# A change to a kernel

A Trainium2 kernel in raw Bass for eight cores. Each change is traced through the code before it is run; then its result is given, and at the end why.

## The inputs

The reference program's inputs, by name, type and shape, before any split over the cores:

~~~text
L0_attn_x: float32 [8, 2048, 1024]
L0_attn_time_decay: float32 [1024]
L0_attn_time_first: float32 [1024]
L0_attn_time_mix_k: float32 [1, 1, 1024]
L0_attn_time_mix_v: float32 [1, 1, 1024]
L0_attn_time_mix_r: float32 [1, 1, 1024]
L0_attn_W_k: float32 [1024, 1024]
L0_attn_W_v: float32 [1024, 1024]
L0_attn_W_r: float32 [1024, 1024]
L0_attn_W_o: float32 [1024, 1024]
L0_ffn_wqkv: float32 [2, 1024, 1536]
L0_ffn_q_scale: float32 [2, 64]
L0_ffn_k_scale: float32 [2, 64]
L0_ffn_wo: float32 [2, 512, 1024]
L0_ffn_ln_g: float32 [2, 1024]
L0_ffn_ln_b: float32 [2, 1024]
L0_ffn_w1: float32 [2, 1024, 5460]
L0_ffn_b1: float32 [2, 5460]
L0_ffn_w2: float32 [2, 2730, 1024]
L0_ffn_b2: float32 [2, 1024]
~~~

## The kernel

This version passes the check below. Parts that the changes do not touch are left out, as marked.

~~~python
import math
import numpy as np
from contextlib import ExitStack
import concourse.bass as bass
import concourse.mybir as mybir
from concourse.bass_utils import run_bass_kernel_spmd
F32 = mybir.dt.float32
BF16 = mybir.dt.bfloat16
AF = mybir.ActivationFunctionType
ALU = mybir.AluOpType
AX = mybir.AxisListType
T = 2048
D = 1024
CH = 8
NCORES = 8
HEADS = 8
DH = 64
INNER = 512
HID = 2730
NJ = 22
NSLOT = 44
WIN = 512
FT = 512
NF = T // FT
NT = T // 128
# ... lines 26 to 31 stand in the diff
    base = (2.0 * i + 0.4 * 64.0) / (1.4 * 64.0)
    t = np.arange(T, dtype=np.float64)
    ang = t[:, None] * inv_freq[None, :]
    power = (t - T // 2) / float(WIN // 2)
    scl = base[None, :] ** power[:, None]
    cos = np.cos(ang)
    sin = np.sin(ang)
    def mk(tabc, tabs):
        cs = np.concatenate([tabc, tabc], 1)
        sn = np.concatenate([-tabs, tabs], 1)
        return cs, sn
    csq, snq = mk(cos * scl * 8.0, sin * scl * 8.0)
    csk, snk = mk(cos / scl, sin / scl)
    rot = np.concatenate([csq, csk, snq, snk], 1)
    rot = np.ascontiguousarray(rot, np.float32)
    cbf = {}
    segsbf = []
    def addbf(name, arr):
        cbf[name] = np.asarray(arr, np.float32)
        segsbf.append(name)
    addbf("ident", np.eye(128, dtype=np.float32))
    a = np.arange(128)[:, None]
    j = np.arange(128)[None, :]
    addbf("maskA", np.where(j >= a, 0.0, NEG))
    addbf("maskB", np.where(j <= a, 0.0, NEG))
    resident = ["ident", "maskA", "maskB"]
    return cbf, segsbf, rot, resident
def _pack(cdict, order):
    offs = {}
    cols = 0
    for nm in order:
        a = cdict[nm].reshape(128, -1)
        offs[nm] = (cols, a.shape[1])
# ... lines 65 to 73 left out
        self.sem = sem
# ... lines 75 to 82 left out
    def at(self, *name):
        return self.table.get(name, 1) if self.dry else self.table[name]
# ... lines 85 to 91 left out
def build(nc):
    dt = lambda nm, shp, k=None: (nc.dram_tensor(nm, shp, F32, kind=k)
                                  if k else nc.dram_tensor(nm, shp, F32)).ap()
    x_h = dt("x", [T, D], "ExternalInput")
    out_h = dt("out", [T, D], "ExternalOutput")
# ... lines 97 to 102 left out
    wkT_h = dt("wkT", [D, D], "ExternalInput")
    wvT_h = dt("wvT", [D, D], "ExternalInput")
    wrT_h = dt("wrT", [D, D], "ExternalInput")
    woT_h = dt("woT", [D, D], "ExternalInput")
    wqkv_h = dt("wqkv", [2, D, 1536], "ExternalInput")
    wof_h = dt("wof", [2, INNER, D], "ExternalInput")
    w1i_h = dt("w1i", [2, D, NSLOT * 128], "ExternalInput")
    w2p_h = dt("w2p", [2, NJ * 128, D], "ExternalInput")
    x1_h = nc.dram_tensor("x1", [T, D], BF16).ap()
    ya_h = dt("ya", [T + 1, D])
    yb_h = dt("yb", [T + 1, D])
    b2r_h = dt("b2r", [2, D], "ExternalInput")
    es = ExitStack()
    with es:
        sem = lambda nm: es.enter_context(nc.semaphore(nm))
        pe_done, dve_done, act_done, pool_done = (
            Done(sem("pe_done")), Done(sem("dve_done")),
            Done(sem("act_done")), Done(sem("pool_done")))
        ENGINES = (pe_done, dve_done, act_done, pool_done)
        smw_in, cbf_in, zero_out = sem("smw_in"), sem("cbf_in"), sem("zero_out")
# ... lines 123 to 132 left out
        ya_out = [[sem(f"ya{l}{k}_out") for k in range(3)] for l in range(2)]
# ... lines 134 to 155 left out
        WK = fsb("WK", [128, CH, D], BF16)
        WV = fsb("WV", [128, CH, D], BF16)
        WR = fsb("WR", [128, CH, D], BF16)
        WO = fsb("WO", [128, CH, D], BF16)
        XA = fsb("XA", [128, 2, D], F32)
        XB = fsb("XB", [128, 2, D], F32)
        HT = fsb("HT", [128, 2, D], BF16)
        H = fsb("H", [128, 2, CH, FT + 2], BF16)
        DX = fsb("DX", [128, CH, FT], BF16)
        XK = fsb("XK", [128, CH, FT], BF16)
        XV = fsb("XV", [128, CH, FT], BF16)
        XR = fsb("XR", [128, CH, FT], BF16)
        WKVR = fsb("WKVR", [128, 2, CH, FT], BF16)
# ... lines 169 to 173 left out
        SG = fsb("SG", [128, 2, 2, FT], BF16)
        RG = fsb("RG", [128, 2, 2, FT], BF16)
        VT = fsb("VT", [128, 2, 2, FT], BF16)
        BB = fsb("BB", [128, 2, FT + 2], BF16)
        AA = fsb("AA", [128, 2, FT + 2], BF16)
        UN = fsb("UN", [128, 2, FT], BF16)
        QD = fsb("QD", [128, 2, FT], F32)
        RQ = fsb("RQ", [128, 2, FT], BF16)
        Z = fsb("Z", [128, 2, D], F32)
        X1T = fsb("X1T", [128, 2, D], BF16)
        CPP = fsb("CPP", [128, CH], F32)
        CBB = fsb("CBB", [128, CH], BF16)
        CAA = fsb("CAA", [128, CH], BF16)
        NU = fsb("NU", [128, CH], F32)
        TM = fsb("TM", [128, 3, CH], F32)
        BS1 = fsb("BS1", [128, 12], F32)
        BS2 = fsb("BS2", [128, 12], F32)
        MV1 = fsb("MV1", [128, NT, 4], F32)
        MV2 = fsb("MV2", [128, 2, 4], F32)
        MV3 = fsb("MV3", [128, 2, 4], F32)
        ZJ = fsb("ZJ", [128, D], BF16)
        PK = front.enter_context(nc.psum_tensor("pk", [128, 2048], F32))
        PR = front.enter_context(nc.psum_tensor("pr", [128, 1024], F32))
        PO = front.enter_context(nc.psum_tensor("po", [128, 1024], F32))
        front.close()
        class Attn:
            def __init__(self, l):
                pa = ExitStack()
                asb = lambda nm, shp, dty: pa.enter_context(
                    nc.sbuf_tensor(nm + f"_l{l}", shp, dty))
                self.WQKV = asb("WQKV", [128, CH, 1536], BF16)
                asb("W1HOLE", [128, 32768], BF16)
                self.WOF = asb("WOF", [128, 4, D], BF16)
# ... lines 207 to 229 stand in the diff
                pa.close()
            def bank(self, b):
                return self.PS[:, 512 * b:512 * b + 512]
            def slot(self, hp):
                return 1536 if hp == 3 else 0
            def score(self, hp):
                return self.PS[:, self.slot(hp):self.slot(hp) + 1280]
            def spare(self, hp):
                o = self.slot(hp) + 1280
                return self.PS[:, o:o + 256].bitcast(BF16)
            def qkv(self, n, i):
                return self.bank(i if n == 0 else 3 + i)
            def wo(self, half):
                return self.bank(3 + half)
            def hqt(self, n):
                return self.bank((2, 5, 7)[n]).bitcast(BF16)
            def qkt(self):
                return self.bank(5).bitcast(BF16)
            def ptr(self):
                return self.bank(6).bitcast(BF16)
            def o(self):
                return self.bank(7)
        class Ffn:
            def __init__(self, l):
                pb = ExitStack()
                bsb = lambda nm, shp, dty: pb.enter_context(
                    nc.sbuf_tensor(nm + f"_l{l}", shp, dty))
                self.W1G = [None] * 6
                for g in (4, 5, 0, 1, 2, 3):
                    self.W1G[g] = bsb(f"W1G{g}", [128, CH, 1024 if g < 5 else 512], BF16)
                self.W2P = bsb("W2P", [128, NJ, 1024], BF16)
                self.HACT = bsb("HACT", [128, NJ, FT], BF16)
                self.HB = bsb("HB", [128, CH, FT], BF16)
                self.ZN = bsb("ZN", [128, 4, D], BF16)
                self.YL = bsb("YL", [128, 2, D], F32)
                self.YS = bsb("YS", [128, 3, D], F32)
                self.B2 = bsb("B2B", [128, D], F32)
                self.GE = bsb("GE", [128, 2, FT], BF16)
                self.X1 = bsb("X1T", [128, 2, D], BF16)
# ... lines 269 to 275 left out
                self.TP = [ps(f"tp{i}", 1024, BF16) for i in range(2)]
                pb.close()
        A, F = [], []
        for l in range(2):
            A.append(Attn(l))
            F.append(Ffn(l))
# ... lines 282 to 307 left out
        def tr_pe(pe, t):
# ... lines 309 to 312 left out
            for c in range(CH):
# ... lines 314 to 316 left out
        def gemm_pe(pe, dst, W, X, oc, *name):
            for kc in range(CH):
                i = pe.matmul(dst, W[:, kc, oc * 128:oc * 128 + 128], X[:, kc, :],
                              start=(kc == 0), stop=(kc == CH - 1))
            i.then_inc(pe_done.sem, pe_done.tick(*name))
        def out_pe(pe, g):
# ... lines 323 to 326 left out
            elif g == 13:
# ... lines 328 to 330 left out
            for half in range(2):
                for kc in range(CH):
                    i = pe.matmul(po(g)[:, 512 * half:512 * half + 512],
                                  WKVR[:, bb % 2, kc, tc * 128:tc * 128 + 128],
                                  WO[:, kc, 512 * half:512 * half + 512],
                                  start=(kc == 0), stop=(kc == CH - 1))
# ... lines 337 to 379 left out
        def hq_pe(pe, l, n):
            R = A[l]
            pe.wait_ge(yt_in[l][n % 4], 32 * (n // 4 + 1))
            for c in range(CH):
                i = pe.transpose(R.hqt(n)[:, c * 128:c * 128 + 128],
                                 R.YT[:, n % 4, c * 128:c * 128 + 128], cbf("ident"))
            i.then_inc(pe_done.sem, pe_done.tick("ht", l, n))
        def hq_half(pe, l, n, half):
            R = A[l]
            pe.wait_ge(yt_in[l][n % 4], 32 * (n // 4 + 1))
            qk_tr(pe, R.spare(1 + half), R.YT[:, n % 4, 512 * half:512 * half + 512])
        def qkv_pe(pe, l, n, w):
            R = A[l]
            if w == 0:
                pe.wait_ge(dve_done.sem, dve_done.at("hq", l, n, 1))
                if n == 2:
                    pe.wait_ge(dve_done.sem, dve_done.at("t2", l, 1, 1))
                    pe.wait_ge(act_done.sem, act_done.at("sq", l, 1, 0))
                elif n > 2:
                    pe.wait_ge(act_done.sem, act_done.at("ex", l, n - 3, 3, 1))
            for kc in range(CH):
                i = pe.matmul(R.qkv(n, w), R.HQ[:, n % 2, kc, :],
                              R.WQKV[:, kc, 512 * w:512 * w + 512],
                              start=(kc == 0), stop=(kc == CH - 1))
# ... lines 404 to 409 left out
        def score_pe(pe, l, n, hp):
            R = A[l]
            S = R.score(hp)
            ch = window(n)
            if hp == 0:
                pe.wait_ge(act_done.sem, act_done.at("kr", l, n))
                pe.wait_ge(act_done.sem, act_done.at("qz", l, n))
                if n:
                    pe.wait_ge(act_done.sem, act_done.at("ex", l, n - 1, 2, 1))
                    if n + 2 < NT:
                        pe.wait_ge(dve_done.sem, dve_done.at("hq", l, n + 2, 1))
                else:
                    pe.wait_ge(dve_done.sem, dve_done.at("t2", l, 0, 1))
                    pe.wait_ge(act_done.sem, act_done.at("sq", l, 0, 0))
                    pe.wait_ge(pool_done.sem, pool_done.at("qz", l, 1))
            elif hp == 1:
                pe.wait_ge(act_done.sem, act_done.at("ex", l, n, 0, 1))
                if n + 3 < NT:
                    hq_half(pe, l, n + 3, 0)
            elif hp == 2:
                pe.wait_ge(act_done.sem, act_done.at("ex", l, n, 1, 1))
# ... lines 431 to 433 left out
            else:
                if n:
                    pe.wait_ge(dve_done.sem, dve_done.at("ya", l, n - 1, 1))
                if n + 1 < NT:
                    pe.wait_ge(act_done.sem, act_done.at("kr", l, n + 1))
                if n == 0:
                    pe.wait_ge(dve_done.sem, dve_done.at("t2", l, 2, 1))
# ... lines 441 to 459 left out
        def ptr_pe(pe, l, n, hp, h):
            R = A[l]
            nk = len(window(n))
            u = 4 * n + hp
            pe.wait_ge(act_done.sem, act_done.at("ex", l, n, hp, h))
            if h:
                pe.wait_ge(act_done.sem, act_done.at("pt", l, n, hp, 0))
            elif u:
                pe.wait_ge(dve_done.sem, dve_done.at("pt", l, (u - 1) // 4, (u - 1) % 4, 1))
                if hp == 1 and n:
                    pe.wait_ge(act_done.sem, act_done.at("of", l, n - 1))
# ... lines 471 to 474 left out
            i.then_inc(pe_done.sem, pe_done.tick("tp", l, n, hp, h))
        def pv_pe(pe, l, n, hp):
            R = A[l]
# ... lines 478 to 480 left out
                    pe.wait_ge(dve_done.sem, dve_done.at("on", l, n - 1))
# ... lines 482 to 495 left out
        def ot_pe(pe, l, n):
            R = A[l]
            pe.wait_ge(dve_done.sem, dve_done.at("on", l, n))
# ... lines 499 to 502 left out
        def qkt_pe(pe, l, n):
            R = A[l]
            if n + 1 < NT:
                pe.wait_ge(act_done.sem, act_done.at("vr", l, n + 1))
            else:
                pe.wait_ge(act_done.sem, act_done.at("ex", l, n - 2, 3, 1))
            pe.wait_ge(pool_done.sem, pool_done.at("qn", l, n))
            qk_tr(pe, R.qkt()[:, 0:512], R.QKB[:, n % 2, 0:512])
            qk_tr(pe, R.qkt()[:, 512:1024], R.QKB[:, n % 2, 512:1024]
                  ).then_inc(pe_done.sem, pe_done.tick("qkt", l, n))
        def wo_pe(pe, l, n, half):
            R = A[l]
            if half == 0:
                pe.wait_ge(act_done.sem, act_done.at("of", l, n))
                if n + 3 < NT:
                    pe.wait_ge(dve_done.sem, dve_done.at("t2", l, n + 3, 1))
                    pe.wait_ge(act_done.sem, act_done.at("sq", l, n + 3, 0))
                else:
                    pe.wait_ge(act_done.sem, act_done.at("ex", l, n if n + 1 == NT else n, 3, 1))
# ... lines 522 to 526 left out
        def attn_pe(pe, l):
            R = A[l]
            for n in range(3):
                if l == 0:
                    if n == 0:
                        pe.wait_ge(dve_done.sem, dve_done.at("dd", NPS - 1))
                    elif n == 1:
# ... lines 534 to 542 left out
            qk_tr(pe, R.ptr()[:, 0:512], R.QKB[:, 0, 0:512])
            qk_tr(pe, R.ptr()[:, 512:1024], R.QKB[:, 0, 512:1024]
                  ).then_inc(pe_done.sem, pe_done.tick("qkt", l, 0))
            score_pe(pe, l, 0, 0)
            for n in range(NT):
                ahead = n + 2 < NT
                if ahead:
                    qkv_pe(pe, l, n + 2, 0)
                if n:
                    pv_pe(pe, l, n - 1, 3)
                ptr_pe(pe, l, n, 0, 0)
                ptr_pe(pe, l, n, 0, 1)
                score_pe(pe, l, n, 1)
                if ahead:
                    qkv_pe(pe, l, n + 2, 1)
                if n:
                    ot_pe(pe, l, n - 1)
                if ahead:
                    qkv_pe(pe, l, n + 2, 2)
                pv_pe(pe, l, n, 0)
                ptr_pe(pe, l, n, 1, 0)
                if n:
                    wo_pe(pe, l, n - 1, 0)
                if n + 1 < NT:
                    qkt_pe(pe, l, n + 1)
                score_pe(pe, l, n, 2)
                ptr_pe(pe, l, n, 1, 1)
                if n:
                    wo_pe(pe, l, n - 1, 1)
                score_pe(pe, l, n, 3)
                ptr_pe(pe, l, n, 2, 0)
                pv_pe(pe, l, n, 1)
                ptr_pe(pe, l, n, 2, 1)
                if n + 1 < NT:
# ... lines 577 to 605 stand in the diff
                    jp = j % 2
                    if fb == 0 and j % 4 == 0:
                        pe.wait_ge(w1_in[l][j // 4], 16)
                    if fb or j >= 2:
                        pe.wait_ge(dve_done.sem,
                                   dve_done.at("hact", l, fb, j - 2) if j >= 2
                                   else dve_done.at("hact", l, fb - 1, NJ - 2 + j))
                    for bank, s_ in ((R.BG[jp], 2 * j + 1), (R.BA[jp], 2 * j)):
                        for kc in range(CH):
                            i = pe.matmul(bank[:],
                                          R.W1G[j // 4][:, kc, s_ % 8 * 128:
                                                        s_ % 8 * 128 + 128],
                                          R.HB[:, kc, :], start=(kc == 0),
                                          stop=(kc == CH - 1))
                        i.then_inc(pe_done.sem,
                                   pe_done.tick("w1g" if s_ % 2 else "w1a", l, fb, j))
                if fb == 0:
                    pe.wait_ge(w2_in[l], 96)
                for tc in range(4):
                    for half in range(2):
                        first = tc == 0 and half == 0
                        if first:
                            pe.wait_ge(dve_done.sem, dve_done.at("hact", l, fb, NJ - 3))
                            if fb:
                                pe.wait_ge(dve_done.sem, dve_done.at("ys", l, fb - 1, 3, 0))
                        elif fb or tc:
                            pe.wait_ge(dve_done.sem,
                                       dve_done.at("ys", l, fb, tc - 1, half) if tc
                                       else dve_done.at("ys", l, fb - 1, 3, 1))
                        for j in range(NJ):
                            if first and j >= NJ - 2:
                                pe.wait_ge(dve_done.sem, dve_done.at("hact", l, fb, j))
                            i = pe.matmul(R.BY[half][:],
                                          R.HACT[:, j, tc * 128:tc * 128 + 128],
                                          R.W2P[:, j, half * 512:half * 512 + 512],
                                          start=(j == 0), stop=(j == NJ - 1))
                        i.then_inc(pe_done.sem, pe_done.tick("w2", l, fb, tc, half))
                    if tc < 2 and fb + 1 < NF:
                        zt_pe(pe, l, fb + 1, tc)
# ... lines 645 to 664 left out
        def z_v(v, g):
# ... lines 666 to 670 left out
            else:
                v.wait_ge(zero_out, 32)
# ... lines 673 to 818 left out
        def hq_v(v, l, n):
            R = A[l]
# ... lines 821 to 823 left out
            v.tensor_copy(R.HQ[:, n % 2, :, :],
                          R.hqt(n).rearrange("p (c n) -> p c n", c=8)
                          ).then_inc(dve_done.sem, dve_done.tick("hq", l, n, 1))
        def hqh_v(v, l, n, half):
            R = A[l]
            v.wait_ge(pe_done.sem, pe_done.at("s", l, n - 3, 1 + half))
            v.tensor_copy(R.HQ[:, n % 2, 4 * half:4 * half + 4, :],
                          R.spare(1 + half).rearrange("p (c n) -> p c n", c=4)
                          ).then_inc(dve_done.sem, dve_done.tick("hq", l, n, half))
        def rope_v(v, l, n, w):
            R = A[l]
            p = n % 2
            qk = R.qkv(n, w).rearrange("p (h d) -> p h d", h=8)
            t1 = R.T1[:, p, 512 * w:512 * w + 512].rearrange("p (h d) -> p h d", h=8)
            t2 = R.T2[:, p, 512 * w:512 * w + 512].rearrange("p (h d) -> p h d", h=8)
            rt = R.RT[:, n // 4 % 2, n % 4, :].rearrange("p (s w d) -> p s w d", s=2, w=2)
# ... lines 840 to 845 left out
            v.tensor_tensor(t1, qk, rt[:, 0, w].unsqueeze(1).to_broadcast([128, 8, 64]),
                            ALU.mult).then_inc(dve_done.sem, dve_done.tick())
            v.tensor_tensor(t2[:, :, 0:32], qk[:, :, 32:64],
                            rt[:, 1, w, 0:32].unsqueeze(1).to_broadcast([128, 8, 32]),
                            ALU.mult).then_inc(dve_done.sem, dve_done.tick())
            v.tensor_tensor(t2[:, :, 32:64], qk[:, :, 0:32],
                            rt[:, 1, w, 32:64].unsqueeze(1).to_broadcast([128, 8, 32]),
                            ALU.mult).then_inc(dve_done.sem, dve_done.tick("t2", l, n, w))
        def ss_v(v, l, n):
            R = A[l]
# ... lines 856 to 858 left out
            v.reduce_sum(R.SS[:, n % 2, :], R.SQ[:].rearrange("p (h d) -> p h d", h=16),
# ... lines 860 to 863 left out
        def max_v(v, l, n, hp):
            R = A[l]
# ... lines 866 to 868 left out
            if u >= 2:
                v.wait_ge(act_done.sem, act_done.at("ex", l, (u - 2) // 4, (u - 2) % 4, 1))
# ... lines 871 to 875 left out
        def pt_v(v, l, n, hp):
            R = A[l]
            nk = 128 * len(window(n))
            u = 4 * n + hp
            v.wait_ge(pe_done.sem, pe_done.at("tp", l, n, hp, 1))
# ... lines 881 to 884 left out
        def on_v(v, l, n):
            R = A[l]
            v.wait_ge(act_done.sem, act_done.at("ex", l, n, 3, 1))
            if n >= 2:
                v.wait_ge(dve_done.sem, dve_done.at("on", l, n - 2))
            v.reciprocal(R.RC[:, n % 2, :], R.SM[:, n % 2, :]
                         ).then_inc(dve_done.sem, dve_done.tick("rc", l, n))
            v.wait_ge(pe_done.sem, pe_done.at("pv", l, n, 3))
            v.wait_ge(dve_done.sem, dve_done.at("rc", l, n))
            v.tensor_tensor(R.OTK[:, n % 2, :].rearrange("p (h d) -> p h d", h=8),
                            R.o().rearrange("p (h d) -> p h d", h=8),
                            R.RC[:, n % 2, :].unsqueeze(2).to_broadcast([128, 8, 64]),
                            ALU.mult
                            ).then_inc(dve_done.sem, dve_done.tick("on", l, n))
        def ya_v(v, l, n, half):
            R = A[l]
            if half == 0:
                v.wait_ge(yr_in[l][n % 3], 16 * (n // 3 + 1))
            v.wait_ge(pe_done.sem, pe_done.at("wo", l, n, half))
            yr = R.YR[:, n % 3, half * 512:half * 512 + 512]
            v.tensor_tensor(yr, yr, R.wo(half), ALU.add
                            ).then_inc(dve_done.sem, dve_done.tick("ya", l, n, half))
        def attn_v(v, l):
            for n in range(3):
                hq_v(v, l, n)
                if n < 2:
                    rope_v(v, l, n, 0)
                    rope_v(v, l, n, 1)
                    ss_v(v, l, n)
            max_v(v, l, 0, 0)
            for n in range(NT):
                ahead = n + 2 < NT
                if n:
                    on_v(v, l, n - 1)
                pt_v(v, l, n, 0)
                if ahead:
                    rope_v(v, l, n + 2, 0)
                max_v(v, l, n, 1)
                if n + 3 < NT:
# ... lines 924 to 929 stand in the diff
                if n + 3 < NT:
                    hqh_v(v, l, n + 3, 1)
                pt_v(v, l, n, 1)
                if n:
                    ya_v(v, l, n - 1, 1)
                max_v(v, l, n, 3)
# ... lines 936 to 945 stand in the diff
            for h in range(2):
                v.wait_ge(dve_done.sem, dve_done.n)
                v.bn_stats(R.BS[:, k, 6 * h:6 * h + 6], src[:, 512 * h:512 * h + 512]
                           ).then_inc(dve_done.sem, dve_done.tick())
            v.wait_ge(dve_done.sem, dve_done.n)
            v.bn_aggr(R.MV[:, k, 0:2], R.BS[:, k, :]
                      ).then_inc(dve_done.sem, dve_done.tick(*name))
        def zs_v(v, l, fb, p):
            R = F[l]
            for k in range(2):
                v.wait_ge(yl_in[l][k], 32 * (2 * fb + p + 1))
                lnstat_v(v, R, R.YL[:, k, :], k, "zv", l, fb, 2 * p + k)
        def zn_v(v, l, fb, p):
            R = F[l]
            v.wait_ge(act_done.sem, act_done.at("zr", l, fb, p))
            if fb:
                v.wait_ge(pe_done.sem, pe_done.at("zt", l, fb - 1, p, 1))
            for k in range(2):
                v.wait_ge(dve_done.sem, dve_done.n)
                v.tensor_scalar(R.ZN[:, 2 * p + k, :], R.YL[:, k, :],
                                R.MV[:, k, 0:1], R.MV[:, k, 2:3],
                                ALU.subtract, ALU.mult
                                ).then_inc(dve_done.sem,
                                           dve_done.tick("zn", l, fb, 2 * p + k))
        def hb_v(v, l, fb, p):
            R = F[l]
            for half in range(2):
                v.wait_ge(pe_done.sem, pe_done.at("zt", l, fb, p, half))
                for cc in range(4):
# ... lines 975 to 992 stand in the diff
                    v.wait_ge(pe_done.sem, pe_done.at("w1a", l, fb, j))
                    v.wait_ge(act_done.sem, act_done.at("gelu", l, fb, j))
                    v.wait_ge(dve_done.sem, dve_done.n)
                    v.scalar_tensor_tensor(R.HACT[:, j, :], R.BA[jp][:],
                                           smw(f"b1i{l}")[:, 2 * j:2 * j + 1],
                                           R.GE[:, jp, :], ALU.add, ALU.mult
                                           ).then_inc(dve_done.sem,
                                                      dve_done.tick("hact", l, fb, j))
                    if fb + 1 < NF and j in (7, 15):
                        zs_v(v, l, fb + 1, j // 8)
                    if fb + 1 < NF and j in (9, 17):
                        zn_v(v, l, fb + 1, j // 8 - 1)
                for tc in range(4):
                    n = 4 * fb + tc
                    for half in range(2):
                        v.wait_ge(pe_done.sem, pe_done.at("w2", l, fb, tc, half))
                        v.wait_ge(pool_done.sem, pool_done.at("yb2", l, n))
                        v.wait_ge(dve_done.sem, dve_done.n)
                        ys = R.YS[:, n % 3, half * 512:half * 512 + 512]
                        v.tensor_tensor(ys, ys, R.BY[half][:], ALU.add
                                        ).then_inc(dve_done.sem,
                                                   dve_done.tick("ys", l, fb, tc, half))
                    if l == 1:
                        lnstat_v(v, R, R.YS[:, n % 3, :], 2 + n % 2, "fv", n)
                    if tc < 2 and fb + 1 < NF:
                        hb_v(v, l, fb + 1, tc)
                    if l == 1:
                        v.wait_ge(act_done.sem, act_done.at("fr", n))
                        v.wait_ge(dve_done.sem, dve_done.n)
                        v.tensor_scalar(R.YS[:, n % 3, :], R.YS[:, n % 3, :],
                                        R.MV[:, 2 + n % 2, 0:1],
                                        R.MV[:, 2 + n % 2, 2:3],
                                        ALU.subtract, ALU.mult
# ... lines 1026 to 1042 left out
        def ht_s(s, t):
# ... lines 1044 to 1048 left out
            s.activation(H[:, b % 2, :, 2 + tc * 128:2 + tc * 128 + 128],
                         rot(rot_t(t)).bitcast(BF16).rearrange("p (c n) -> p c n", c=CH),
                         AF.Copy).then_inc(act_done.sem, act_done.tick("ht", t))
        def sc_s(s, m, b):
# ... lines 1053 to 1055 left out
            for c in range(CH):
# ... lines 1057 to 1099 left out
        def y0_s(s, g):
# ... lines 1101 to 1108 left out
            s.activation(MV3[:, g % 2, 2:3], MV3[:, g % 2, 1:2], AF.Ln,
                         scale=1.0 / D, bias=smw("eps")
# ... lines 1111 to 1159 left out
        def sq_s(s, l, n, w):
            R = A[l]
# ... lines 1162 to 1164 left out
            s.activation(R.SQ[:, 512 * w:512 * w + 512], R.qkv(n, w), AF.Square
                         ).then_inc(act_done.sem, act_done.tick("sq", l, n, w))
        def vr_s2(s, l, n):
            R = A[l]
# ... lines 1169 to 1171 left out
        def rn_s(s, l, n):
            R = A[l]
# ... lines 1174 to 1181 left out
        def qk_src(l, n, o):
            src = (A[l].qkt() if n else A[l].ptr())[:, o:o + 512]
            return src.rearrange("p (c n) -> p c n", c=4)
        def qz_s(s, l, n):
            R = A[l]
# ... lines 1187 to 1191 left out
        def kr_s(s, l, n):
            R = A[l]
# ... lines 1194 to 1196 left out
        def ex_s(s, l, n, hp, h):
            R = A[l]
# ... lines 1199 to 1201 left out
            if h == 0:
                s.wait_ge(dve_done.sem, dve_done.at("nb", l, n, hp))
                if u >= 2:
                    s.wait_ge(pe_done.sem, pe_done.at("tp", l, (u - 2) // 4, (u - 2) % 4, 1))
# ... lines 1206 to 1209 left out
            s.activation(R.PRB[:, u % 2, h, 0:nk], S[:, 640 * h:640 * h + nk],
                         AF.Exp, bias=R.MX[:, u % 2, h:h + 1],
                         accum_out=R.SM[:, n % 2, 2 * hp + h:2 * hp + h + 1]
                         ).then_inc(act_done.sem, act_done.tick("ex", l, n, hp, h))
        def pt_s(s, l, n, hp):
            R = A[l]
            nk = 128 * len(window(n))
            u = 4 * n + hp
            s.wait_ge(pe_done.sem, pe_done.at("tp", l, n, hp, 0))
# ... lines 1219 to 1222 left out
        def of_s(s, l, n):
            R = A[l]
            s.wait_ge(pe_done.sem, pe_done.at("ot", l, n))
            if n >= 2:
                s.wait_ge(pe_done.sem, pe_done.at("wo", l, n - 2, 1))
            s.activation(R.OF[:, n % 2, :, :],
                         R.ptr()[:, 0:512].rearrange("p (c n) -> p c n", c=4), AF.Copy
                         ).then_inc(act_done.sem, act_done.tick("of", l, n))
        def attn_s(s, l):
            for n in range(2):
                sq_s(s, l, n, 0)
                sq_s(s, l, n, 1)
                vr_s2(s, l, n)
                rn_s(s, l, n)
            qz_s(s, l, 0)
            kr_s(s, l, 0)
            for n in range(NT):
                ahead = n + 2 < NT
                ex_s(s, l, n, 0, 0)
                ex_s(s, l, n, 0, 1)
                pt_s(s, l, n, 0)
                if ahead:
                    sq_s(s, l, n + 2, 0)
                    sq_s(s, l, n + 2, 1)
                if n:
                    of_s(s, l, n - 1)
                ex_s(s, l, n, 1, 0)
                if ahead:
                    vr_s2(s, l, n + 2)
                ex_s(s, l, n, 1, 1)
                pt_s(s, l, n, 1)
                if n + 1 < NT:
                    qz_s(s, l, n + 1)
# ... lines 1256 to 1261 stand in the diff
                if ahead:
                    rn_s(s, l, n + 2)
                pt_s(s, l, n, 3)
            of_s(s, l, NT - 1)
        def rstd_s(s, R, k, w, ready, *name):
            s.wait_ge(dve_done.sem, ready)
            s.wait_ge(act_done.sem, act_done.n)
            s.activation(R.MV[:, k:k + w, 2:3], R.MV[:, k:k + w, 1:2], AF.Ln,
                         bias=smw("eps")).then_inc(act_done.sem, act_done.tick())
            s.wait_ge(act_done.sem, act_done.n)
            s.activation(R.MV[:, k:k + w, 2:3], R.MV[:, k:k + w, 2:3], AF.Exp,
# ... lines 1273 to 1280 stand in the diff
                    s.wait_ge(pe_done.sem, pe_done.at("w1g", l, fb, j))
                    if fb or j >= 2:
                        s.wait_ge(dve_done.sem,
                                  dve_done.at("hact", l, fb, j - 2) if j >= 2
                                  else dve_done.at("hact", l, fb - 1, NJ - 2 + j))
                    s.wait_ge(act_done.sem, act_done.n)
                    s.activation(R.GE[:, jp, :], R.BG[jp][:], AF.Gelu,
                                 bias=smw(f"b1i{l}")[:, 2 * j + 1:2 * j + 2]
                                 ).then_inc(act_done.sem,
                                            act_done.tick("gelu", l, fb, j))
                    if fb + 1 < NF and j in (7, 15):
                        p = j // 8
                        rstd_s(s, R, 0, 2, dve_done.at("zv", l, fb + 1, 2 * p + 1),
                               "zr", l, fb + 1, p)
                for tc in range(4 if l == 1 else 0):
                    n = 4 * fb + tc
                    rstd_s(s, R, 2 + n % 2, 1, dve_done.at("fv", n), "fr", n)
        def negmean_g(g, MV, ready, *name):
            g.wait_ge(act_done.sem, ready)
            g.tensor_scalar(MV[:, 3:4], MV[:, 0:1], MV[:, 2:3], -1.0, ALU.mult, ALU.mult
                            ).then_inc(pool_done.sem, pool_done.tick(*name))
        def nz_g(g, q):
            g.wait_ge(dve_done.sem, dve_done.at("m1", q))
            g.wait_ge(pool_done.sem, pool_done.at("n2", q))
            if q >= 2:
                g.wait_ge(act_done.sem, act_done.at("y0", q - 2))
            g.tensor_tensor(MV3[:, q % 2, 0:1], MV2[:, q % 2, 3:4], MV1[:, q, 0:1],
                            ALU.subtract
                            ).then_inc(pool_done.sem, pool_done.tick("nz", q))
        def n3_g(g, q):
            g.wait_ge(act_done.sem, act_done.at("r3", q))
            g.tensor_tensor(MV3[:, q % 2, 3:4], MV3[:, q % 2, 0:1], MV3[:, q % 2, 2:3],
                            ALU.mult
# ... lines 1314 to 1344 left out
        def front_g(g):
# ... lines 1346 to 1363 left out
            for ps in range(NPS + 6):
# ... lines 1365 to 1383 left out
                elif ps == NPS:
# ... lines 1385 to 1387 left out
                elif ps == NPS + 1:
# ... lines 1389 to 1392 left out
                elif ps <= NPS + 3:
# ... lines 1394 to 1399 left out
        def wof_g(g, l):
            g.dma_start(out=A[l].WOF[:], in_=wof_h[l].rearrange("(kc p) o -> p kc o", p=128)
                        ).then_inc(wa_in[l], 16)
        def wa_g(g, l):
            g.dma_start(out=A[l].WQKV[:], in_=wqkv_h[l].rearrange("(c p) o -> p c o", p=128)
# ... lines 1405 to 1407 left out
        def yt_g(g, l, n):
            R = A[l]
            r0 = n * 128
            if l == 0:
# ... lines 1412 to 1414 left out
                else:
                    g.wait_ge(zero_out, 32)
# ... lines 1417 to 1419 left out
            g.dma_start(out=R.YT[:, n % 4, 0:512], in_=ya_h[r0 + 1:r0 + 129, 0:512]
                        ).then_inc(yt_in[l][n % 4], 16)
            g.dma_start(out=R.YT[:, n % 4, 512:1024], in_=ya_h[r0:r0 + 128, 512:1024]
                        ).then_inc(yt_in[l][n % 4], 16)
        def rt_g(g, l, fb):
            R = A[l]
# ... lines 1426 to 1428 left out
            rt = R.RT[:, fb % 2, :, :]
            g.tensor_tensor(rt, rt, R.QKS[:].unsqueeze(1).to_broadcast([128, 4, 256]),
                            ALU.mult
                            ).then_inc(pool_done.sem, pool_done.tick("rt", l, fb))
        def qkb_g(g, l, n):
            R = A[l]
            p = n % 2
            for w in range(2):
                ws = slice(512 * w, 512 * w + 512)
                g.wait_ge(dve_done.sem, dve_done.at("t2", l, n, w))
                g.tensor_tensor(R.T1[:, p, ws], R.T1[:, p, ws], R.T2[:, p, ws], ALU.add
                                ).then_inc(pool_done.sem, pool_done.tick("ka", l, n, w))
        def qkn_g(g, l, n):
            R = A[l]
# ... lines 1443 to 1447 left out
            g.tensor_tensor(R.QKB[:, p, :].rearrange("p (h d) -> p h d", h=16),
                            R.T1[:, p, :].rearrange("p (h d) -> p h d", h=16),
# ... lines 1450 to 1452 left out
        def attn_g(g, l):
            R = A[l]
# ... lines 1455 to 1486 left out
        def w1_g(g, l, i):
            je = min(4 * i + 4, NJ)
            g.dma_start(out=F[l].W1G[i][:],
# ... lines 1490 to 1492 left out
        def yb2_g(g, l, n):
            R = F[l]
# ... lines 1495 to 1497 left out
        def fo_g(g, m):
            R = F[1]
# ... lines 1500 to 1504 left out
        def ffn_g(g, l):
            R = F[l]
# ... lines 1507 to 1535 left out
        def front_y(y):
# ... lines 1537 to 1540 left out
            y.dma_start(out=ya_h[0:1, :], in_=Z[0:1, 1, :]).then_inc(zero_out, 16)
            y.dma_start(out=yb_h[0:1, :], in_=Z[0:1, 1, :]).then_inc(zero_out, 16)
# ... lines 1543 to 1556 left out
                                in_=Z[:, g % 2, :]).then_inc(y0_out[g % 2], 16)
                if ps == NPS + 1:
                    y.wait_ge(dve_done.sem, dve_done.at("wk", NPS - 1))
                    y.wait_ge(act_done.sem, act_done.at("rq", NPS - 1))
                    tables_y(y, 0)
        def yr_y(y, l, n):
            if l == 0:
                y.wait_ge(y0_out[n % 2], 16 * (n // 2 + 1))
            if n >= 3:
                y.wait_ge(ya_out[l][n % 3], 16 * (n // 3))
            y.dma_start(out=A[l].YR[:, n % 3, :],
                        in_=ya_h[1 + n * 128:1 + n * 128 + 128, :]
                        ).then_inc(yr_in[l][n % 3], 16)
        def rt_y(y, l, fb):
            if fb >= 2:
                y.wait_ge(dve_done.sem, dve_done.at("t2", l, 4 * fb - 5, 1))
            y.dma_start(out=A[l].RT[:, fb % 2, :, :],
                        in_=rot_h[fb * FT:fb * FT + FT, :]
                        .rearrange("(t p) c -> p t c", p=128)
                        ).then_inc(rot_in[l][fb % 2], 16)
        def tables_y(y, l):
            y.dma_start(out=A[l].QKS[:], in_=qks_h[l:l + 1, :].to_broadcast([128, 256])
                        ).then_inc(qks_in[l], 16)
            rt_y(y, l, 0)
            rt_y(y, l, 1)
        def attn_y(y, l):
            R = A[l]
            if l:
                y.wait_ge(pe_done.sem, pe_done.at("w2", 0, NF - 1, 3, 1))
                wait_stores(y, yf_out[0], 4 * NF)
                tables_y(y, 1)
            for n in range(3):
                yr_y(y, l, n)
# ... lines 1590 to 1606 stand in the diff
                y.dma_start(out=R.YL[:, tc % 2, 0:512],
                            in_=yb_h[1 + r0:1 + r0 + 128, 0:512]
                            ).then_inc(yl_in[l][tc % 2], 16)
                y.dma_start(out=R.YL[:, tc % 2, 512:1024],
                            in_=yb_h[r0:r0 + 128, 512:1024]
                            ).then_inc(yl_in[l][tc % 2], 16)
        def ys_y(y, l, n):
            R = F[l]
            if n >= 3:
                y.wait_ge(yf_out[l][n % 3], 16 * (n // 3))
            y.dma_start(out=R.YS[:, n % 3, :], in_=yb_h[1 + n * 128:1 + n * 128 + 128, :]
                        ).then_inc(ys_in[l][n % 3], 16)
            if l == 1:
                if n >= 2:
                    y.wait_ge(pool_done.sem, pool_done.at("fo", n - 2))
                y.dma_start(out=R.X1[:, n % 2, :], in_=x1_h[n * 128:n * 128 + 128, :]
                            ).then_inc(x1_in[n % 2], 16)
        def ffn_y(y, l):
            R = F[l]
            y.wait_ge(pe_done.sem, pe_done.at("wo", l, NT - 1, 1))
# ... lines 1627 to 1633 stand in the diff
                if fb + 1 < NF:
                    yl_y(y, l, fb + 1)
                for tc in range(4):
                    n = 4 * fb + tc
                    if n + 2 < 4 * NF:
                        ys_y(y, l, n + 2)
                    if l == 0:
                        y.wait_ge(dve_done.sem, dve_done.at("ys", l, fb, tc, 1))
                        y.dma_start(out=ya_h[1 + n * 128:1 + n * 128 + 128, :],
                                    in_=R.YS[:, n % 3, :]
                                    ).then_inc(yf_out[l][n % 3], 16)
                    else:
                        y.wait_ge(pool_done.sem, pool_done.at("fo", n))
                        y.dma_start(out=out_h[n * 128:n * 128 + 128, :],
                                    in_=R.YS[:, n % 3, :]
                                    ).then_inc(yf_out[l][n % 3], 16)
            if l == 1:
                wait_stores(y, yf_out[1], 4 * NF)
        def tensor_program(pe):
            rwkv_pe(pe)
            for l in range(2):
                attn_pe(pe, l)
                ffn_pe(pe, l)
        def vector_program(v):
            rwkv_v(v)
            for l in range(2):
                attn_v(v, l)
                ffn_v(v, l)
        def scalar_program(s):
            rwkv_s(s)
            for l in range(2):
                attn_s(s, l)
                ffn_s(s, l)
# ... lines 1667 to 1726 left out
def _prep_weights(inp):
# ... lines 1728 to 1739 left out
    w1i = np.zeros((2, D, NSLOT, 128), np.float32)
# ... lines 1741 to 1744 left out
    d["w1i"] = w1i.reshape(2, D, NSLOT * 128)
    w2 = inp["L0_ffn_w2"]
    w2p = np.zeros((2, NJ * 128, D), np.float32)
# ... lines 1748 to 1769 left out
~~~

## The check

Each version is built for the chip and then run in the instruction-level simulator with its race detector on. The run must end, and the outputs must be finite and agree with the reference within bounds. A version can fail by a data race, a semaphore race, a deadlock, NaN or inf, wrong values, a read of memory that it has not written, or a refusal by the build. The simulator fills memory that was never written with NaN and refuses most reads of bytes that still belong to an earlier tile.

## Change 1, to the kernel above

~~~diff
--- before.py
+++ after.py
@@ -26,6 +26,7 @@
 NPS = 4 * NF
 NEG = -1.0e30
 RING = 8
+YRGAP = 96
 def _host_consts():
     i = np.arange(32, dtype=np.float64)
     inv_freq = 1.0 / (10000.0 ** (2.0 * i / 64.0))
@@ -207,23 +208,24 @@
                 self.KR = asb("KR", [128, 4, RING, 128], BF16)
                 self.VR = asb("VR", [128, RING, 512], BF16)
                 self.QZ = asb("QZ", [128, 2, 4, 3, 128], BF16)
-                self.T1 = asb("T1", [128, 2, 1024], F32)
-                self.T2 = asb("T2", [128, 2, 1024], F32)
-                self.SQ = asb("SQ", [128, 1024], F32)
-                self.QKB = asb("QKB", [128, 2, 1024], BF16)
                 self.PRB = asb("PRB", [128, 2, 2, 640], BF16)
                 self.PTB = asb("PTB", [128, 2, 2, 640], BF16)
                 self.OTK = asb("OTK", [128, 2, 512], BF16)
                 self.OF = asb("OF", [128, 2, 4, 128], BF16)
-                self.YT = asb("YT", [128, 4, D], BF16)
-                self.HQ = asb("HQ", [128, 2, CH, 128], BF16)
-                self.RT = asb("RT", [128, 2, 4, 256], F32)
-                self.QKS = asb("QKS", [128, 256], F32)
                 self.SS = asb("SS", [128, 2, 16], F32)
                 self.RN = asb("RN", [128, 4, 16], F32)
                 self.MX = asb("MX", [128, 2, 2], F32)
                 self.SM = asb("SM", [128, 2, 8], F32)
                 self.RC = asb("RC", [128, 2, 8], F32)
+                self.T1 = asb("T1", [128, 2, 1024], F32)
+                self.T2 = asb("T2", [128, 2, 1024], F32)
+                self.SQ = asb("SQ", [128, 1024], F32)
+                self.QKB = asb("QKB", [128, 2, 1024], BF16)
+                self.YT = asb("YT", [128, 4, D], BF16)
+                self.HQ = asb("HQ", [128, 2, CH, 128], BF16)
+                self.RT = asb("RT", [128, 2, 4, 256], F32)
+                self.QKS = asb("QKS", [128, 256], F32)
+                asb("YRGAP", [128, YRGAP], F32)
                 self.YR = asb("YR", [128, 3, D], F32)
                 self.PS = pa.enter_context(
                     nc.psum_tensor(f"psa_l{l}", [128, 4096], F32))
@@ -577,29 +579,38 @@
                     score_pe(pe, l, n + 1, 0)
                 ptr_pe(pe, l, n, 3, 0)
                 pv_pe(pe, l, n, 2)
+                if n + 1 == NT:
+                    zt_pe(pe, l, 0, 0)
                 ptr_pe(pe, l, n, 3, 1)
             pv_pe(pe, l, NT - 1, 3)
+            zt_pe(pe, l, 0, 1)
             ot_pe(pe, l, NT - 1)
             wo_pe(pe, l, NT - 1, 0)
             wo_pe(pe, l, NT - 1, 1)
+        def tp(l, fb, p, half):
+            if fb:
+                return F[l].TP[half][:]
+            return A[l].bank((0, 1, 2, 5)[2 * p + half]).bitcast(BF16)
         def zt_pe(pe, l, fb, p):
             R = F[l]
             pe.wait_ge(dve_done.sem, dve_done.at("zn", l, fb, 2 * p + 1))
             for half in range(2):
-                if fb or p:
+                if fb == 0:
+                    pe.wait_ge(act_done.sem,
+                               act_done.at("ex", l, NT - 1, 3 if p and half else 2, 1))
+                elif fb > 1 or p:
                     pe.wait_ge(dve_done.sem,
                                dve_done.at("hb", l, fb if p else fb - 1, 1 - p, half))
                 for tt in range(2):
                     for cc in range(4):
                         c = half * 4 + cc
                         i = pe.transpose(
-                            R.TP[half][:, cc * 256 + tt * 128:cc * 256 + tt * 128 + 128],
+                            tp(l, fb, p, half)[:, cc * 256 + tt * 128:
+                                               cc * 256 + tt * 128 + 128],
                             R.ZN[:, 2 * p + tt, c * 128:c * 128 + 128], cbf("ident"))
                 i.then_inc(pe_done.sem, pe_done.tick("zt", l, fb, p, half))
         def ffn_pe(pe, l):
             R = F[l]
-            zt_pe(pe, l, 0, 0)
-            zt_pe(pe, l, 0, 1)
             for fb in range(NF):
                 pe.wait_ge(dve_done.sem, dve_done.at("hb", l, fb, 1, 1))
                 for j in range(NJ):
@@ -924,6 +935,8 @@
                     hqh_v(v, l, n + 3, 0)
                 if ahead:
                     rope_v(v, l, n + 2, 1)
+                else:
+                    zs_v(v, l, 0, n + 2 - NT)
                 if n:
                     ya_v(v, l, n - 1, 0)
                 max_v(v, l, n, 2)
@@ -936,10 +949,15 @@
                 pt_v(v, l, n, 2)
                 if ahead:
                     ss_v(v, l, n + 2)
+                if not ahead:
+                    zn_v(v, l, 0, n + 2 - NT)
                 if n + 1 < NT:
                     max_v(v, l, n + 1, 0)
+                else:
+                    hb_v(v, l, 0, 0)
                 pt_v(v, l, n, 3)
             on_v(v, l, NT - 1)
+            hb_v(v, l, 0, 1)
             ya_v(v, l, NT - 1, 0)
             ya_v(v, l, NT - 1, 1)
         def lnstat_v(v, R, src, k, *name):
@@ -975,18 +993,13 @@
                     c = half * 4 + cc
                     v.wait_ge(dve_done.sem, dve_done.n)
                     v.tensor_scalar(R.HB[:, c, p * 256:p * 256 + 256],
-                                    R.TP[half][:, cc * 256:cc * 256 + 256],
+                                    tp(l, fb, p, half)[:, cc * 256:cc * 256 + 256],
                                     smw(f"lng{l}")[:, c:c + 1],
                                     smw(f"lnb{l}")[:, c:c + 1], ALU.mult, ALU.add
                                     ).then_inc(dve_done.sem,
                                                dve_done.tick("hb", l, fb, p, half))
         def ffn_v(v, l):
             R = F[l]
-            for p in range(2):
-                zs_v(v, l, 0, p)
-                zn_v(v, l, 0, p)
-            hb_v(v, l, 0, 0)
-            hb_v(v, l, 0, 1)
             for fb in range(NF):
                 for j in range(NJ):
                     jp = j % 2
@@ -1256,6 +1269,10 @@
                     kr_s(s, l, n + 1)
                 ex_s(s, l, n, 2, 0)
                 ex_s(s, l, n, 2, 1)
+                if not ahead:
+                    p = n + 2 - NT
+                    rstd_s(s, F[l], 0, 2, dve_done.at("zv", l, 0, 2 * p + 1),
+                           "zr", l, 0, p)
                 pt_s(s, l, n, 2)
                 ex_s(s, l, n, 3, 0)
                 ex_s(s, l, n, 3, 1)
@@ -1273,8 +1290,6 @@
                          scale=-0.5).then_inc(act_done.sem, act_done.tick(*name))
         def ffn_s(s, l):
             R = F[l]
-            for p in range(2):
-                rstd_s(s, R, 0, 2, dve_done.at("zv", l, 0, 2 * p + 1), "zr", l, 0, p)
             for fb in range(NF):
                 for j in range(NJ):
                     jp = j % 2
@@ -1590,17 +1605,26 @@
             for n in range(NT):
                 if n % 4 == 3 and n // 4 + 2 < NF:
                     rt_y(y, l, n // 4 + 2)
+                if n == NT - 3:
+                    yl_y(y, l, 0, 0, 2)
+                elif n == NT - 2:
+                    yl_y(y, l, 0, 2, 4)
                 y.wait_ge(dve_done.sem, dve_done.at("ya", l, n, 1))
                 y.dma_start(out=yb_h[1 + n * 128:1 + n * 128 + 128, :],
                             in_=R.YR[:, n % 3, :]
                             ).then_inc(ya_out[l][n % 3], 16)
                 if n + 3 < NT:
                     yr_y(y, l, n + 3)
-        def yl_y(y, l, fb):
+        def yl_y(y, l, fb, t0=0, t1=4):
             R = F[l]
-            for tc in range(4):
+            for tc in range(t0, t1):
                 n = 4 * fb + tc
                 r0 = n * 128
+                if n == 0:
+                    y.wait_ge(zero_out, 32)
+                    y.wait_ge(dve_done.sem, dve_done.at("t2", l, NT - 1, 1))
+                if fb == 0:
+                    y.wait_ge(ya_out[l][n % 3], 16 * (n // 3 + 1))
                 if n >= 2:
                     y.wait_ge(dve_done.sem, dve_done.at(
                         "zn", l, fb if tc >= 2 else fb - 1, (tc - 2) % 4))
@@ -1627,7 +1651,6 @@
             wait_stores(y, ya_out[l], 4 * NF)
             y.dma_start(out=R.B2[:], in_=b2r_h[l:l + 1, :].to_broadcast([128, D])
                         ).then_inc(b2_in[l], 16)
-            yl_y(y, l, 0)
             ys_y(y, l, 0)
             ys_y(y, l, 1)
             for fb in range(NF):
~~~

### Trace

1. Hunks in order.
 - `YRGAP = 96` is added.
 - Attn's SBUF order changes: T1, T2, SQ, QKB, YT, HQ, RT, QKS move behind RC, then a `YRGAP` tensor of 96 F32, then YR.
 - `zt_pe(l,0,0/1)` moves from `ffn_pe` into `attn_pe`, and `tp()` sends fb 0 to attention banks 0, 1, 2, 5.
 - `zs_v`/`zn_v`/`hb_v` for fb 0 move into `attn_v` at n = 14, 15 and its tail; `hb_v` reads `tp()`.
 - `rstd_s` for fb 0 moves into `attn_s`.
 - `yl_y(l,0)` is split into tiles 0-1 at n=13 and tiles 2-3 at n=14, with new waits, and leaves `ffn_y`.

2. PE banks. At n=15, heads hp 0 to 2 use columns 0-1279 (banks 0, 1 and half of 2); hp 3 uses 1536-2815 (banks 3, 4 and half of 5). `zt(0,0)` writes banks 0 and 1 after `ex(15,2,1)`; `zt(0,1)` writes bank 2 after the same tick and bank 5 after `ex(15,3,1)`. `ptr` uses bank 6, `o` bank 7, `wo` banks 3 and 4. Each bank's last reader in the printed score path is ScalarE's exp, named by the wait. A [128, 2048-byte] bank viewed as BF16 has 1024 columns, and cc*256+tt*128 reaches 1024 exactly. Transposing BF16 with unit step is a legal output.

3. Do the moved waits form a cycle? Sync at n=13 loads YL tiles 0, 1 after `t2(15,1)`, which DVE issues at its n=13, and after stores 0 and 1. DVE's `zs_v(0)` at n=14 precedes `ya_v(13,0)`, but Sync issues those loads before it waits on `ya(13,1)`. At Sync n=14, tiles 2, 3 wait for `zn(0,0)` and `zn(0,1)`, from DVE's n=14. ScalarE's rstd at n=14 waits on `zv`, already queued on DVE, and on ScalarE's own earlier ticks. At n=15, `zt(0,0)` waits on `zn(0,1)`, and `hb_v(0,0)` follows `pt_v(15,2)`, while PE's earlier `ptr(15,3,0)` needs `ex(15,3,0)`, whose `max_v(15,3)` is queued before. No cycle appears in the printed lines.

4. Does the early Ffn data land on live Attn bytes? Both classes open their own stack and close it (`pa.close()`, `pb.close()`), so they share addresses. WQKV is 24576 B and W1HOLE 65536 B, total 90112; W1G is 16384+8192+4*16384 = 90112. Offsets below count from there, unpadded.
 - Attn: WOF 8192, KR 16384, VR 24576, QZ 30720, PRB 35840, PTB 40960, OTK 43008, OF 45056, SS 45184, RN 45440, MX 45456, SM 45520, RC 45584 (ends). T1 ends 53776, T2 61968, SQ 66064, QKB 70160, YT 78352, HQ 82448, RT 90640, QKS 91664, YRGAP 92048; YR is 92048-104336.
 - Ffn: W2P ends 45056, HACT 67584, HB 75776, ZN 83968; YL is 83968-92160; YS 92160-104448.

5. HB (67584-75776) covers part of QKB and YT. QKB for n=15 is last read by `qkt_pe(15)` in PE's n=14, before `zt(0,0)` on the in-order PE, whose tick `hb_v` awaits. ZN[0..1] (75776-79872) covers the end of YT and HQ slot 0. YT tile 15 is read by `hq_half` at n=12, and `qkv_pe(14)` reads HQ slot 0 at n=12. ZN[2..3] covers HQ slot 1, read by `qkv_pe(15)` at n=13, and the beginning of RT. These reads sit behind chains through `s` and `t2(15,1)`, so they close.

6. YL over RT and QKS: the new wait on `t2(l, 15, 1)` follows the last rope read of RT. QKS is read by `rt_g` before the last RT use, so that is closed as well.

7. YL over YR. Unpadded, YL ends at 92160 while YR starts at 92048, so YL[1]'s last 112 bytes, columns 996 to 1023, are the first 28 floats of YR[0] on every partition. Could padding separate them? Rounding every tensor to 32 B adds 16 B for MX (YR at 92064); rounding to 64 B adds 48 B (92096). Both still overlap; only rounding to 128 B or more would clear it, and no printed line shows that. QKS to YL's end needs 496 unpadded bytes, and the gap gives 384.

8. Is YR[0] live then? n%3 == 0 includes n=15. At Sync n=12 the loop runs `yr_y(y, l, 15)`: it waits `ya_out[0]` >= 80 and loads YR[0], incrementing `yr_in[l][0]`. At n=13, before the store, `yl_y(y, l, 0, 0, 2)` issues the tc=1 loads; the second writes `YL[:, 1, 512:1024]`, including those shared bytes. Its waits are `zero_out`, `t2(15,1)`, `ya_out[0] >= 16` and `ya_out[1] >= 16`. None names `yr_in[0]`, whose only printed waiter is `ya_v(15,0)` at the end. The Trainium skill's DMA page states that two DMAs through the same engine are not ordered in their writes, so queue order does not close this pair.

9. Further consequences: `ya_v(15,0)` reads and rewrites the shared columns of YR[0] after the YL load, and at n=14 Sync loads tile 3 into YL[1] again. That second load happens after `zn(0,1)`, while YR[0] still awaits its add. So tile 15 would also add onto the wrong residual values even if the writes were ordered.

10. Remaining place: `hb_v(0,1)` now precedes `ya_v(15,0)` and `ya_v(15,1)` on VectorE. `ffn_pe` fb 0 starts j=0 after only `hb(l,0,1,1)` and `w1_in[l][0]`, so the old implied wait for `ya(15,1)` is gone. If BG[0] or BA[0] lies in bank 3 or 4, a matmul can meet the VectorE read of `wo`. Those bank lines are left out, so nothing rests on this.

11. Weighing. No build limit or cycle was found. The firmest fault is the overlap of YL[1] with YR[0]: two DMA writes to the same bytes with no semaphore between them, issued on every schedule at layer 0's n=12 and n=13. Wrong values would follow later, but the detector should meet the unordered writes first. The forecast is a data race; the remaining doubt is coarser allocator padding.

Verdict before the run: it fails with a data race (chance of passing: 11 in 100).

### Result

The version failed with a data race.

~~~text
RaceCondition: Single-core race (core 0)
WRITE(YL_l0) without proper synchronization with prior op WRITE(YR_l0) that updates yr00_in to 96, but this WRITE only waited on yr00_in >= 80. Both are SDMA packets (numbered per (queue, engine) ring, over the whole run, in the order their producers registered them): prior is packets on HWDGE queue of SP (qSPDynamicHW) engines 0,1,2,3,4,5,6,7,8,9,10,11,12,13,14,15 (#100 on engine 0); current is packets on HWDGE queue of SP (qSPDynamicHW) engines 0,1,2,3,4,5,6,7,8,9,10,11,12,13,14,15 (#104 on engine 0): same ring (engine 0), but no packet from #100 up to (not including) #104 carries DMB or WB, [cut]
Prior Instruction I-21802 :  SP DMACopy out=[dt.float32@YR_l0_set:[[3072, 128], [1, 1024]]] in=[dt.float32@ya_set+1967104:[[1024, 128], [1, 1024]]] queue=qSPDynamicHW mode=Copy oob_is_err=True cce_op=AluOpType.bypass single_packet=False ant_dge_precooked=True  update:S[yr00_in]+=16
Current Instruction I-21810 :  SP DMACopy out=[dt.float32@YL_l0_set+1536:[[2048, 128], [1, 512]]] in=[dt.float32@yb_set+131584:[[1024, 128], [1, 512]]] queue=qSPDynamicHW mode=Copy oob_is_err=True cce_op=AluOpType.bypass single_packet=False ant_dge_precooked=True  update:S[yl01_in]+=16
~~~

## Trying a fix

Steps 7 and 8 found it: prior I-21802 loads `YR[:, 0, :]` and takes yr00_in to 96; current I-21810 writes `YL[:, 1, 512:1024]`, knowing only 80. The message is cut after DMB or WB. Unpadded, a repair needs 496 gap bytes: 124 floats, preserving early loads.

~~~diff
--- before.py
+++ after.py
@@ -27,5 +27,5 @@
 NEG = -1.0e30
 RING = 8
-YRGAP = 96
+YRGAP = 124
 def _host_consts():
     i = np.arange(32, dtype=np.float64)
~~~

With 124 floats YR, unpadded, starts at 92160, exactly where YL ends, and ends at 104448 with YS, so both writes and step 9's corruption close without moving a load. Allocator rounding would only push YR further. The remaining risk is a hidden second fault: step 10's lost order between `ya(l, NT - 1, 1)` and the first feed-forward matmuls, or a left-out Pool load landing on the reordered tensors. The space fault itself is firm. Chance of passing: 80 in 100.

The patched version failed with a data race.

~~~text
PsumBankConflict: PSUM bank conflict (core 0): PE WRITE(bg1_l0) and the earlier DVE READ(psa_l0) both use PSUM bank 3, partitions 0-31, and nothing orders them: the earlier instruction is DVE instruction #832 and engine PE is only synchronized with DVE instructions through #831. Two engines may not access one 2048-byte PSUM bank within the same 32-partition quadrant at the same time, reads included and whether or not their bytes overlap (here partitions 0-127 on DVE and 0-127 on PE): the bank is one single-ported RAM per partition and the hardware does not arbitrate. On trn2 the NEFF runs to completion and NRT reports TRAINIUM_NC_ERROR_TYPE_PSUM_COLLISION (NRT_EXEC_COMPLETED_WITH_ERR, code 1004), a colliding read can return corrupted data and a colliding Activation or DVE write is mostly dropped; measured for every pairing of a PE write, an Activation read or write and a DVE read or write in one block, clean across quadrants and across banks. Order the two with a semaphore wait, or put them on different banks. (neuron-cc's scheduler fences such pairs, in a pass concourse does not run
~~~

### A second try, on top of the first

The run shows the first fault gone: the YL and YR race is no longer reported, and the collision that step 10 left open now shows. PE writes `bg1_l0` in bank 3 while VectorE's instruction #832 reads `psa_l0` there; PE is ordered only through #831. Bank 3 is `wo(0)`, so #832 is likely `ya_v(l, 15, 0)`. Its neighbour is `hb_v(l, 0, 1)`, whose last tick `ffn_pe` awaits. The change moved that `hb_v` ahead of both `ya_v` calls, so the wait on `hb` stopped covering them. A repair can order PE's feed-forward writes after both halves, the second being bank 4. One wait on `ya(l, NT - 1, 1)` at the head of `ffn_pe` does so and keeps the early normalisation.

~~~diff
--- before.py
+++ after.py
@@ -612,4 +612,5 @@
         def ffn_pe(pe, l):
             R = F[l]
+            pe.wait_ge(dve_done.sem, dve_done.at("ya", l, NT - 1, 1))
             for fb in range(NF):
                 pe.wait_ge(dve_done.sem, dve_done.at("hb", l, fb, 1, 1))
~~~

VectorE counts in order, so `ya(l, 15, 1)` covers `ya(l, 15, 0)`, `on` and the last `pt` too, and ScalarE's read for `of(l, 15)` already precedes `wo_pe`. No cycle arises: `ya_v` needs `wo`, issued earlier on PE, and the YR load. No count or size changes. A further fault could still hide in layer 1 or in the left-out Pool loads over the reordered tensors, which weighs less than the two faults now closed. Chance of passing: 86 in 100.

The patched version passed the check.

The passing run bears out both mends together. The bank conflict appeared only after `YRGAP = 124` was in, and the `ya` wait closed it; the wait was not run without the larger gap. The patched version was not run on a chip. It cures both faults. The wait also holds the j = 0 matmuls until VectorE's last adds are done. Whether they need it is not shown: the second run stopped at its report for `bg1_l0`, and the lines that place `BG[0]` and `BA[0]` are left out.

## Why change 1 failed

Two rules decide the case. By the code, YL and YR share addresses, and the Trainium skill's DMA page says that two DMAs through one engine are not ordered in their writes. Before the change YL was loaded in `ffn_y`, after `wait_stores(y, ya_out[l], 4 * NF)`, so after the last store from YR.

The second rule is in the Trainium skill's PSUM page: two engines may not access one bank in the same 32-partition quadrant at once. Before the change `hb_v(v, l, 0, 1)` stood in `ffn_v`, behind both last `ya_v` calls on VectorE, so PE's wait for `hb` covered them.

A chip would be harmed by the first fault: even with ordered writes, `ya_v(15,0)` would add onto YL data in the first columns of `YR[0]`. By that PSUM page, accesses that meet in the second raise a collision error, and a colliding read can return wrong data. Neither was run on a chip.

The trace in hindsight. The forecast was right, by the reported cause. Steps 7 and 8 decided it. The result settles step 7's padding doubt: the allocator did not round far enough to clear the overlap, and a gap of 124 floats passed in the patched version. Step 10 left open whether the early feed-forward matmuls meet VectorE's read of `wo`, since the bank lines are left out, and claimed nothing. The second run shows that they do, in bank 3. The buffer there is `bg1_l0`, likely `BG[1]`, which j = 1 writes, and not `BG[0]` or `BA[0]`, the two that the step weighed. Steps 5 and 6 lean partly on left-out waits; no run reported a fault there.

To carry over. When loads of a later phase move forward into a phase that shares its addresses, add up both layouts in bytes. For each overlap, find the wait that orders the new DMA after the older buffer's last load and use. When an instruction moves ahead of others on its engine, check which waits on its tick also covered those others, PSUM banks included.
